# A change to a kernel

A Trainium2 kernel in raw Bass. Each change is traced through the code before it is run; then its result is given, and at the end why.

## The inputs

From the reference program:

~~~python
kernel_name = 'mk_seq_postln_d1_jaxref_r8_41ce86'
_drawn_inputs = setup_inputs
def setup_inputs(seed: int=0):
    np.random.seed(seed)
    _w = jnp.asarray
    def _L0_attn_setup():
        import jax, jax.numpy as jnp
        import numpy as np
        HEADS = 16
        DIM_HEAD = 64
        B, T, C = (4, 256, 128)
        def apply_rope(x):
            d = x.shape[-1]
            seq_len = x.shape[1]
            inv_freq = 1.0 / 10000.0 ** (jnp.arange(0, d, 2, dtype=jnp.float32) / d)
            pos = jnp.arange(seq_len, dtype=jnp.float32)
            ang = pos[:, None] * inv_freq[None, :]
            sin = jnp.sin(ang)[None]
            cos = jnp.cos(ang)[None]
            x1, x2 = (x[..., 0::2], x[..., 1::2])
            rot = jnp.stack([x1 * cos - x2 * sin, x1 * sin + x2 * cos], axis=-1)
            return rot.reshape(x.shape)
        key = jax.random.key(seed)
        ks = jax.random.split(key, 6)
        inner = HEADS * DIM_HEAD
        w = 0.02
        return {'x': jax.random.normal(ks[0], (B, T, C), dtype=jnp.float32), 'Wq': jax.random.normal(ks[1], (C, inner), dtype=jnp.float32) * w, 'Wk': jax.random.normal(ks[2], (C, inner), dtype=jnp.float32) * w, 'Wv': jax.random.normal(ks[3], (C, inner), dtype=jnp.float32) * w, 'Wo': jax.random.normal(ks[4], (inner, C), dtype=jnp.float32) * w, 'bo': jnp.zeros((C,), dtype=jnp.float32)}
    _L0_attn_in = _L0_attn_setup()
    def _L0_ffn_setup():
        import jax, jax.numpy as jnp
        import numpy as np
        B, S, H, E, K, I = (4, 256, 128, 8, 2, 512)
        GATE_EPS = 1e-06
        LN_EPS = 1e-05
        key = jax.random.key(seed)
        k0, k1, k2, k3 = jax.random.split(key, 4)
        x = jax.random.normal(k0, (B, S, H), jnp.float32)
        gate_w = jax.random.normal(k1, (E, H), jnp.float32) * np.float32(np.sqrt(2.0 / (H + E)))
        expert_bias = jnp.zeros((E,), jnp.float32)
        w_up = jax.random.normal(k2, (E, I, H), jnp.float32) * np.float32(np.sqrt(2.0 / (H + I)))
        w_down = jax.random.normal(k3, (E, H, I), jnp.float32) * np.float32(np.sqrt(2.0 / (H + I)))
        return {'x': x, 'gate_w': gate_w, 'expert_bias': expert_bias, 'w_up': w_up, 'w_down': w_down}
    _L0_ffn_in = _L0_ffn_setup()
    _d = {'L0_attn_x': _L0_attn_in['x'], 'L0_attn_Wq': _L0_attn_in['Wq'], 'L0_attn_Wk': _L0_attn_in['Wk'], 'L0_attn_Wv': _L0_attn_in['Wv'], 'L0_attn_Wo': _L0_attn_in['Wo'], 'L0_attn_bo': _L0_attn_in['bo'], 'L0_ffn_gate_w': _L0_ffn_in['gate_w'], 'L0_ffn_expert_bias': _L0_ffn_in['expert_bias'], 'L0_ffn_w_up': _L0_ffn_in['w_up'], 'L0_ffn_w_down': _L0_ffn_in['w_down']}
    _x0 = _d['L0_attn_x']
    _d['L0_attn_x'] = jax.random.normal(jax.random.fold_in(jax.random.key(seed), 1), (8, 512, 128), dtype=_x0.dtype)
    del _x0
    return _d
def setup_inputs(seed=0):
    import zlib
    import numpy as np
    out = dict(_drawn_inputs(seed))
    spreads = {'L0_attn_bo': (0.0, 0.1), 'L0_ffn_expert_bias': (0.0, 0.1)}
    factors = {'L0_attn_Wq': 8.0, 'L0_attn_Wk': 8.0}
    for name, (base, spread) in spreads.items():
        noise = np.random.default_rng([zlib.crc32(name.encode()), seed]).standard_normal(out[name].shape)
        drawn = base * np.exp(spread * noise) if base else spread * noise
        out[name] = jnp.asarray(drawn.astype(out[name].dtype))
    for name, factor in factors.items():
        out[name] = (out[name] * factor).astype(out[name].dtype)
    return out
~~~

## The kernel

This version passes the check below. Parts that the changes do not touch are left out, as marked.

~~~python
import concourse.bass as bass
from concourse import mybir
from contextlib import ExitStack
F32 = mybir.dt.float32
ALU = mybir.AluOpType
ACT = mybir.ActivationFunctionType
AX = mybir.AxisListType
P = 128
B, T, C = 8, 512, 128
D = 64
HEADS = 16
PAIRS = HEADS // 2
E, I = 8, 512
QB = T // P
NT = B * QB
IB = I // P
UNITS = B * PAIRS
BLK = 2 * QB
LAG = 3
K = 2
TILES = (B * T * K + E * (P - 1)) // P + 1
TILES += -TILES % 4
REGION = B * T + P
SPARE = E * REGION
Y0 = TILES * P
ROW = C + 2
XT = 4
LN_EPS = 1e-5
ROUTE = 26
POOL_SET = 16
MAGIC = 1.5 * 2.0 ** 23
I32 = mybir.dt.int32
GATE_EPS = 1e-6
NEG = -3.0e38
HUGE = 3.0e38
def build_block(nc, xT_h, x_h, wqkv_h, wo_h, bo_h, cos_h, sin_h, gate_h, ebias_h, wup_h, wdown_h, xrows, yrows, out_h):
    ctx = ExitStack()
    with ctx:
        def sb(name, shape, dtype=F32):
            return ctx.enter_context(nc.sbuf_tensor(name, shape, dtype))
        def ps(name):
            return ctx.enter_context(nc.psum_tensor(name, [P, 512], F32))
        def sem(name):
            return ctx.enter_context(nc.semaphore(name))
        ident = sb("ident", [P, P])
        causal = sb("causal", [P, T])
        cos_t = sb("cos_t", [P, T])
# ... lines 48 to 63 left out
        xs = [sb(f"xs{i}", [P, T]) for i in range(2)]
        wqkv = [sb(f"wqkv{i}", [P, 3 * P]) for i in range(2)]
        wo = [sb(f"wo{i}", [P, C]) for i in range(2)]
        qT = [sb(f"qT{i}", [P, T]) for i in range(2)]
        kM = [sb(f"kM{i}", [P, 2, T]) for i in range(2)]
        V = [sb(f"V{i}", [P, QB, P]) for i in range(2)]
        PT = [sb(f"PT{i}", [P, 2, QB, T]) for i in range(2)]
        OT = [sb(f"OT{i}", [P, T]) for i in range(2)]
        Sm = [sb(f"Sm{i}", [P, T]) for i in range(2)]
        Pr = [sb(f"Pr{i}", [P, T]) for i in range(4)]
        q_cos, q_rot, k_cos, k_rot = (sb(n, [P, T]) for n in ("q_cos", "q_rot", "k_cos", "k_rot"))
        nmax = sb("nmax", [P, BLK])
        rsum = sb("rsum", [P, BLK])
        rinv = sb("rinv", [P, BLK])
        st = sb("st", [P, QB, 6])
        mv = sb("mv", [P, QB, 2])
# ... lines 80 to 105 left out
        y_row = [sb(f"y_row{i}", [P, 1], I32) for i in range(XT)]
        y_weight = [sb(f"y_weight{i}", [P, 1]) for i in range(XT)]
        st2 = sb("st2", [P, NT, 6])
        mv2 = sb("mv2", [P, 2, NT, 2])
        sd2 = sb("sd2", [P, 2, NT])
        rstd2 = sb("rstd2", [P, 2, NT])
        SB = [ps("SB0"), ps("SB1")]
        TB = [ps("TB0"), ps("TB1")]
        QP, KP = ps("QP"), ps("KP")
        OB, YB = ps("OB"), ps("YB")
        XB, HB, GB, FB = [QP, KP], SB, TB, [OB, YB]
        consts_in = sem("consts_in")
        x_in = sem("x_in")
        xw_in = [sem("xw_in0"), sem("xw_in1")]
        wo_in = [sem("wo_in0"), sem("wo_in1")]
        pool_set = sem("pool_set")
        q_proj, k_proj, v_proj = sem("q_proj"), sem("k_proj"), sem("v_proj")
        q_read, k_read = sem("q_read"), sem("k_read")
        q_mul, k_mul = sem("q_mul"), sem("k_mul")
        q_ready, k_ready, v_ready = sem("q_ready"), sem("k_ready"), sem("v_ready")
        scored = sem("scored")
        maxed = sem("maxed")
# ... lines 128 to 133 left out
        o_ready = sem("o_ready")
        y_done = sem("y_done")
        y_added = sem("y_added")
# ... lines 137 to 167 left out
        def x_tile(b, i):
            return x_acc[:, bass.ds(b * QB + i, 1), :].rearrange("p a c -> p (a c)")
        def y_buf(b):
            flat = PT[b // 4][:, :, :, :].rearrange("p h b q -> p (h b q)")
            n = QB * K * C
            return flat[:, (b % 4) * n:(b % 4 + 1) * n].rearrange("p (t c) -> p t c", t=QB)
        block = ctx.enter_context(nc.Block())
        def wait(eng, semaphore, count):
            if not isinstance(count, int) or count > 0:
                eng.wait_ge(semaphore, count)
        def attention_units(eng, emit, peeled=4):
            for n in range(2):
                emit(n, n, n, 0, n == 0, False)
            with eng.Fori(1, PAIRS // 2) as t:
                for n in range(2):
                    emit(2 * t + n, n, None, 0, False, False)
            with eng.Fori(1, B - 1) as b:
                for n in range(peeled):
                    emit(PAIRS * b + n, n % 2, n, b, False, False)
                if peeled < PAIRS:
                    with eng.Fori(peeled // 2, PAIRS // 2) as t:
                        for n in range(2):
                            emit(PAIRS * b + 2 * t + n, n, None, b, False, False)
            for n in range(PAIRS):
                emit(PAIRS * (B - 1) + n, n % 2, n, B - 1, False, n == PAIRS - 1)
        def tiles(eng, emit):
            for n in range(XT):
                emit(n, n, n == 0, False)
            with eng.Fori(1, TILES // XT - 1) as t:
                for n in range(XT):
                    emit(XT * t + n, n, False, False)
            for n in range(XT):
                emit(TILES - XT + n, n, False, n == XT - 1)
        @block.sync
        def _(sp):
            def load_xw(u, p):
                wait(sp, v_proj, u - 1)
                batch, pair = u // PAIRS, u % PAIRS
                sp.dma_start(xs[p][:, :], xT_h[:, bass.ds(batch * T, T)]).then_inc(xw_in[p], 16)
                sp.dma_start(wqkv[p][:, :], wqkv_h[bass.ds(pair, 1), :, :].rearrange("a c n -> c (a n)")).then_inc(xw_in[p], 16)
            def attention_loads(u, p, n, batch, first, last):
                if first:
                    load_xw(0, 0)
                    for dst, src in ((cos_t, cos_h), (sin_t, sin_h), (bo_t, bo_h), (gate_t, gate_h), (ebias_t, ebias_h)):
                        sp.dma_start(dst[:, :], src).then_inc(consts_in, 16)
                    sp.dma_start(x_acc[:, :, :], x_h.rearrange("(t p) c -> p t c", p=P)).then_inc(x_in, 16)
                    sp.dma_start(wup[:, :], wup_h).then_inc(w_in, 16)
                    sp.dma_start(wdown[:, :, :], wdown_h).then_inc(w_in, 16)
                    sp.wait_ge(pad_set, 1)
                    sp.dma_start(xrows[SPARE:SPARE + P, :], pad_row[:, :]).then_inc(spare_sent, 16)
                if not last:
                    load_xw(u + 1, 1 - p)
                wait(sp, y_done, u - 1)
                sp.dma_start(wo[p][:, :], wo_h[bass.ds((u % PAIRS) * P, P), :]).then_inc(wo_in[p], 16)
            attention_units(sp, attention_loads)
            sp.wait_ge(rows_sent, 16 * B * QB * K)
            sp.wait_ge(pads_sent, 16 * E)
            sp.wait_ge(spare_sent, 16)
            sp.wait_ge(tables_ready, 1)
            def tile_loads(t, s, first, last):
                wait(sp, x_tr, t - XT + 1)
                wait(sp, meta_taken, t - XT + 1)
                row = sp.value_load(tile_row[0:1, bass.ds(t, 1)], min_val=0, max_val=SPARE)
                sp.dma_start(xt[s][:, :], xrows[bass.ds(row, P), :]).then_inc(xt_in[s], 16)
            tiles(sp, tile_loads)
            for s in range(XT):
                sp.wait_ge(ys_sent[s], 16 * (TILES // XT))
            y_v = yrows[Y0:Y0 + B * T * K, :].rearrange("(t p k) c -> p t (k c)", p=P, k=K)
            for b in range(B):
                sp.dma_start(y_buf(b), y_v[:, QB * b:QB * b + QB, :]).then_inc(y_in[b], 16)
            out_v = out_h.rearrange("(t p) c -> p t c", p=P)
            for b in range(B):
                sp.wait_ge(out_ready, b + 1)
                sp.dma_start(out_v[:, QB * b:QB * b + QB, :], f_acc[:, QB * b:QB * b + QB, :]).then_inc(out_sent, 16)
            sp.wait_ge(out_sent, 16 * B)
        @block.gpsimd
        def _(pool):
            for p in range(2):
                nc.gpsimd.memset(kM[p][:, :, :], 0.0).then_inc(pool_set, 1)
            nc.gpsimd.memset(ident[:, :], 0.0).then_inc(pool_set, 1)
            nc.gpsimd.memset(causal[:, :], 0.0).then_inc(pool_set, 1)
            nc.gpsimd.iota(order[:, :], pattern=[[-1, E]], base=E, channel_multiplier=0,
                           allow_small_or_imprecise_dtypes=True).then_inc(pool_set, 1)
            nc.gpsimd.memset(pad_row[:, :], 0.0).then_inc(pad_set, 1)
            nc.gpsimd.memset(before_t[:, :], 1.0).then_inc(pool_set, 1)
            nc.gpsimd.memset(ones_t[:, :], 1.0).then_inc(pool_set, 1)
            for dst, pattern, base, step in (
# ... lines 255 to 257 left out
                nc.gpsimd.iota(dst, pattern=pattern, base=base, channel_multiplier=step,
                               allow_small_or_imprecise_dtypes=True).then_inc(pool_set, 1)
            pool.wait_ge(pool_set, 13)
            nc.gpsimd.affine_select(out=before_t[:, :], in_=before_t[:, :], compare_op=ALU.is_gt, fill=0.0,
# ... lines 262 to 267 left out
            def rotate(u, p):
                pool.wait_ge(q_read, u + 1)
                nc.gpsimd.tensor_tensor(q_rot[:, :], q_rot[:, :], sin_t[:, :], ALU.mult).then_inc(q_mul, 1)
                wait(pool, scored, BLK * (u - 1))
                pool.wait_ge(q_mul, u + 1)
                nc.gpsimd.tensor_tensor(qT[p][:, :], q_cos[:, :], q_rot[:, :], ALU.add).then_inc(q_ready, 1)
                pool.wait_ge(k_read, u + 1)
                nc.gpsimd.tensor_tensor(k_rot[:, :], k_rot[:, :], sin_t[:, :], ALU.mult).then_inc(k_mul, 1)
                pool.wait_ge(k_mul, u + 1)
                for h in range(2):
                    half = slice(D * h, D * h + D)
                    nc.gpsimd.tensor_tensor(kM[p][half, h, :], k_cos[half, :], k_rot[half, :], ALU.add).then_inc(k_ready, 1)
            def send_rows(b, choices):
                for i, k in choices:
                    nc.gpsimd.indirect_dma_start(
                        out=xrows, out_offset=bass.IndirectOffsetOnAxis(ap=slot[:, i, k:k + 1], axis=0),
                        in_=pay[:, i, k, :], in_offset=None).then_inc(rows_sent, 16)
            def rows_ready(b):
                pool.wait_ge(slots_ready, b + 1)
                pool.wait_ge(pay_ready, b + 1)
            def attention(u, p, n, batch, first, last):
                if n == 4 and not (isinstance(batch, int) and batch == 0):
                    rows_ready(batch - 1)
                if n is not None and (n == 0 or n > 4):
                    if not (isinstance(batch, int) and batch == 0):
                        wait(pool, rows_sent, 16 * (QB * K * (batch - 1) + K * max(n - 4, 0)))
                rotate(u, p)
                if n is not None and n >= 4 and not (isinstance(batch, int) and batch == 0):
                    pool.wait_ge(k_ready, 2 * u + 2)
                    pool.sem_inc(rows_turn, 1)
                    send_rows(batch - 1, [(n - 4, 0), (n - 4, 1)])
# ... lines 299 to 303 left out
            for e in range(E):
                nc.gpsimd.indirect_dma_start(
                    out=xrows, out_offset=bass.IndirectOffsetOnAxis(ap=pad_slot[:, e:e + 1], axis=0),
                    in_=pad_row[:, :], in_offset=None).then_inc(pads_sent, 16)
            def send_y(t, s, first, last):
                pool.wait_ge(y_ready, t + 1)
                pool.sem_inc(y_turn, 1)
                nc.gpsimd.indirect_dma_start(
                    out=yrows, out_offset=bass.IndirectOffsetOnAxis(ap=y_row[s][:, :], axis=0),
                    in_=ys[s][:, :], in_offset=None).then_inc(ys_sent[s], 16)
            tiles(pool, send_y)
        @block.tensor
        def _(pe):
            def project_qk(u, p):
                pe.wait_ge(xw_in[p], 32 * (u // 2 + 1))
                wait(pe, v_ready, u)
                nc.tensor.matmul(QP[:, :], wqkv[p][:, 0:P], xs[p][:, :], start=True, stop=True).then_inc(q_proj, 1)
                wait(pe, k_read, u)
                nc.tensor.matmul(KP[:, :], wqkv[p][:, P:2 * P], xs[p][:, :], start=True, stop=True).then_inc(k_proj, 1)
            def project_v(u, p):
                pe.wait_ge(q_read, u + 1)
                for kb in range(QB):
                    last = nc.tensor.matmul(QP[:, kb * P:kb * P + P], xs[p][:, kb * P:kb * P + P],
                                            wqkv[p][:, 2 * P:3 * P], start=True, stop=True)
                last.then_inc(v_proj, 1)
            def score(u, p, j):
                g, h, qb = BLK * u + j, j // QB, j % QB
                wait(pe, maxed, g - 1)
                nc.tensor.matmul(SB[j % 2][:, 0:(qb + 1) * P], qT[p][:, qb * P:qb * P + P], kM[p][:, h, 0:(qb + 1) * P],
                                 start=True, stop=True).then_inc(scored, 1)
            def transpose(u, p, j):
                g, qb = BLK * u + j, j % QB
                pe.wait_ge(normed, g + 1)
                wait(pe, pt_ready, g - 1)
                for kb in range(qb + 1):
                    last = nc.tensor.transpose(TB[j % 2][:, kb * P:kb * P + P], Pr[j % 4][:, kb * P:kb * P + P], ident[:, :])
                last.then_inc(transposed, 1)
            def attend(u, p):
                pe.wait_ge(pt_ready, BLK * (u + 1))
                pe.wait_ge(v_ready, u + 1)
                wait(pe, o_ready, u)
                for kb in range(QB):
                    for h in range(2):
                        last = nc.tensor.matmul(OB[D * h:D * h + D, kb * P:T], V[p][:, kb, D * h:D * h + D],
                                                PT[p][:, h, kb, kb * P:T], start=(kb == 0), stop=(kb == QB - 1))
                last.then_inc(pv_done, 1)
            def project_out(u, p):
                pe.wait_ge(wo_in[p], 16 * (u // 2 + 1))
                pe.wait_ge(o_ready, u + 1)
                wait(pe, y_added, u)
                for i in range(QB):
                    last = nc.tensor.matmul(YB[:, i * P:i * P + P], OT[p][:, i * P:i * P + P], wo[p][:, :],
                                            start=True, stop=True)
                last.then_inc(y_done, 1)
            def transpose_x1(b, outputs):
                pe.wait_ge(x1_ready, b + 1)
                pe.wait_ge(o_ready, outputs)
                for i in range(QB):
                    last = nc.tensor.transpose(OB[:, i * P:i * P + P], pay[:, i, 0, 0:C], ident[:, :])
                last.then_inc(x1_tr, 1)
            def logits(b):
                pe.wait_ge(x1T_ready, b + 1)
                for i in range(QB):
                    last = nc.tensor.matmul(OB[:, i * E:i * E + E], x1T[:, i * P:i * P + P], gate_t[:, :],
                                            start=True, stop=True)
                last.then_inc(logits_done, 1)
            def rank(b, outputs):
                pe.wait_ge(chosen, b + 1)
                pe.wait_ge(o_ready, outputs)
                flat = cc[:, :, :].rearrange("p n e -> p (n e)")
                nc.tensor.matmul(OB[:, 0:QB * E], before_t[:, :], flat, start=True, stop=True)
                nc.tensor.matmul(OB[:, QB * E:2 * QB * E], ones_t[:, :], flat, start=True, stop=True).then_inc(ranked, 1)
            def attention(u, p, n, batch, first, last):
                route = n is not None and not (isinstance(batch, int) and batch == 0)
                if first:
                    project_qk(0, 0)
                    project_v(0, 0)
                    pe.wait_ge(pool_set, POOL_SET)
                pe.wait_ge(q_ready, u + 1)
                pe.wait_ge(k_ready, 2 * u + 2)
                for j in range(BLK):
                    score(u, p, j)
                    if j >= LAG:
                        transpose(u, p, j - LAG)
                    elif not first:
                        transpose(u - 1, 1 - p, BLK + j - LAG)
                    if j == 2 and not last:
                        project_qk(u + 1, 1 - p)
                    if route and n == 2 and j == 1:
                        logits(batch - 1)
                    if j == 4 and not first:
                        if route and n == 2:
                            pe.wait_ge(gate_sub, batch)
                        if route and n == 3:
                            pe.wait_ge(slots_ready, batch)
                        attend(u - 1, 1 - p)
                    if j == 6 and not last:
                        project_v(u + 1, 1 - p)
                    if route and n == 1 and j == 6:
                        transpose_x1(batch - 1, u)
                    if route and n == 2 and j == 6:
                        rank(batch - 1, u)
                    if j == 7 and not first:
                        project_out(u - 1, 1 - p)
            attention_units(pe, attention)
            u = UNITS - 1
            for j in range(BLK - LAG, BLK):
                transpose(u, 1, j)
            attend(u, 1)
# ... lines 413 to 417 left out
            def transpose_x(t, s):
                p = s % 2
                pe.wait_ge(xt_in[s], 16 * (t // XT + 1))
                nc.tensor.transpose(XB[p][:, 0:P], xt[s][:, 0:C], ident[:, :]).then_inc(x_tr, 1)
            def expert(t):
                return pe.value_load(tile_expert[0:1, bass.ds(t, 1)], min_val=0, max_val=E - 1)
            def up(t, s, e):
                p = s % 2
                pe.wait_ge(xT_ready, t + 1)
                nc.tensor.matmul(HB[p][:, :], xT[p][:, :], wup[:, bass.ds(e * I, I)], start=True, stop=True).then_inc(up_done, 1)
            def transpose_h(t, s):
                p = s % 2
                pe.wait_ge(gelu_done, t + 1)
                for ib in range(IB):
                    last = nc.tensor.transpose(GB[p][:, ib * P:ib * P + P], hid[p][:, ib * P:ib * P + P], ident[:, :])
                last.then_inc(h_tr, 1)
            def down(t, s, e):
                p = s % 2
                pe.wait_ge(hT_ready, t + 1)
                wait(pe, y_ready, t - 1)
                for ib in range(IB):
                    last = nc.tensor.matmul(FB[p][:, 0:C], hT[p][:, ib * P:ib * P + P],
                                            wdown[:, bass.ds(e * IB + ib, 1), :].rearrange("p a c -> p (a c)"),
                                            start=(ib == 0), stop=(ib == IB - 1))
                last.then_inc(down_done, 1)
            def ffn(t, s, first, last):
                if first:
                    pe.wait_ge(tables_ready, 1)
                    pe.wait_ge(w_in, 32)
                    pe.wait_ge(slots_ready, B)
                    pe.wait_ge(y_added, UNITS)
                    pe.wait_ge(v_ready, UNITS)
                    transpose_x(0, 0)
                e_up = expert(t)
# ... lines 452 to 461 left out
            for t in (TILES - 2, TILES - 1):
                down(t, t % XT, expert(t))
        @block.scalar
        def _(act):
            def copy_v(u, p):
                act.wait_ge(v_proj, u + 1)
                nc.scalar.activation(V[p][:, :, :], QP[:, :].rearrange("k (b f) -> k b f", b=QB), ACT.Copy).then_inc(v_ready, 1)
            def exp(u, p, j):
                g, qb = BLK * u + j, j % QB
                act.wait_ge(maxed, g + 1)
                wait(act, transposed, g - 3)
                n = (qb + 1) * P
                nc.scalar.activation(Pr[j % 4][:, 0:n], Sm[j % 2][:, 0:n], ACT.Exp, bias=nmax[:, j:j + 1], scale=-1.0,
                                     accum_out=rsum[:, j:j + 1]).then_inc(exped, 1)
            def copy_pt(u, p, j):
                h, qb = j // QB, j % QB
                act.wait_ge(transposed, BLK * u + j + 1)
                nc.scalar.activation(PT[p][:, h, 0:qb + 1, qb * P:qb * P + P],
                                     TB[j % 2][:, 0:(qb + 1) * P].rearrange("k (b q) -> k b q", q=P),
                                     ACT.Copy).then_inc(pt_ready, 1)
            def copy_o(u, p):
                act.wait_ge(pv_done, u + 1)
                nc.scalar.activation(OT[p][:, :], OB[:, :], ACT.Copy).then_inc(o_ready, 1)
            def root(b):
                act.wait_ge(eps_set, 1)
                act.wait_ge(var_ready, b + 1)
                nc.scalar.activation(sd[:, :], mv[:, :, 1], ACT.Sqrt, bias=eps_t[:, 0:1]).then_inc(sd_ready, 1)
            def copy_x1T(b):
                act.wait_ge(x1_tr, b + 1)
                nc.scalar.activation(x1T[:, :], OB[:, :], ACT.Copy).then_inc(x1T_ready, 1)
            def copy_rows(b):
                act.wait_ge(x1_ready, b + 1)
                nc.scalar.activation(pay[:, :, 1, 0:C], pay[:, :, 0, 0:C], ACT.Copy).then_inc(pay_ready, 1)
                nc.scalar.activation(x_acc[:, bass.ds(b * QB, QB), :], pay[:, :, 0, 0:C], ACT.Copy).then_inc(x1_kept, 1)
            def exp_logits(b):
                act.wait_ge(gate_sub, b + 1)
                nc.scalar.activation(wt[:, :, :], lg[:, :, :], ACT.Exp).then_inc(gate_exp, 1)
            def attention(u, p, n, batch, first, last):
                route = n is not None and not (isinstance(batch, int) and batch == 0)
                if first:
                    copy_v(0, 0)
                for j in range(BLK):
                    exp(u, p, j)
                    if j >= LAG:
                        copy_pt(u, p, j - LAG)
                    elif not first:
                        copy_pt(u - 1, 1 - p, BLK + j - LAG)
                    if j == 5 and not first:
                        copy_o(u - 1, 1 - p)
                    if j == 7 and not last:
                        copy_v(u + 1, 1 - p)
                    if route and (n, j) == (1, 1):
                        root(batch - 1)
                    if route and (n, j) == (1, 7):
                        copy_x1T(batch - 1)
                    if route and (n, j) == (2, 3):
                        exp_logits(batch - 1)
                    if route and (n, j) == (2, 5):
                        copy_rows(batch - 1)
            attention_units(act, attention)
            u = UNITS - 1
            for j in range(BLK - LAG, BLK):
                copy_pt(u, 1, j)
            copy_o(u, 1)
# ... lines 526 to 529 left out
            def copy_xT(t, s):
                act.wait_ge(x_tr, t + 1)
                nc.scalar.activation(xT[s % 2][:, :], XB[s % 2][:, 0:P], ACT.Copy).then_inc(xT_ready, 1)
            def ffn(t, s, first, last):
                if first:
                    copy_xT(0, 0)
                if not last:
                    copy_xT(t + 1, s + 1)
                act.wait_ge(up_done, t + 1)
                wait(act, h_tr, t - 1)
                nc.scalar.activation(hid[s % 2][:, :], HB[s % 2][:, :], ACT.Gelu).then_inc(gelu_done, 1)
            tiles(act, ffn)
            n_root = 0
            for k in range(B + 1):
                for n, b in ((0, k), (1, k - 1)):
                    if 0 <= b < B:
                        n_root += 1
                        act.wait_ge(var2, n_root)
                        nc.scalar.activation(sd2[:, n, QB * b:QB * b + QB], mv2[:, n, QB * b:QB * b + QB, 1],
                                             ACT.Sqrt).then_inc(root2, 1)
        @block.vector
        def _(dve):
            steps = [0]
            def done(ins):
                steps[0] += 1
                ins.then_inc(chain, 1)
                dve.wait_ge(chain, steps[0])
            swap = [i ^ 1 for i in range(32)]
            def rope_q(u):
                dve.wait_ge(q_proj, u + 1)
                wait(dve, q_ready, u)
                nc.vector.tensor_tensor(q_cos[:, :], QP[:, :], cos_t[:, :], ALU.mult)
                nc.vector.stream_shuffle(q_rot[:, :], QP[:, :], swap).then_inc(q_read, 1)
            def rope_k(u):
                dve.wait_ge(k_proj, u + 1)
                wait(dve, k_ready, 2 * u)
                nc.vector.tensor_tensor(k_cos[:, :], KP[:, :], cos_t[:, :], ALU.mult)
                nc.vector.stream_shuffle(k_rot[:, :], KP[:, :], swap).then_inc(k_read, 1)
            def mask_max(u, j):
                n = (j % QB + 1) * P
                nc.vector.tensor_tensor_reduce(out=Sm[j % 2][:, 0:n], in0=SB[j % 2][:, 0:n], in1=causal[:, T - n:T],
                                               scale=-0.125, scalar=HUGE, op0=ALU.add, op1=ALU.min,
                                               accum_out=nmax[:, j:j + 1]).then_inc(maxed, 1)
            def invert(u, j):
                dve.wait_ge(exped, BLK * u + j + 1)
                nc.vector.reciprocal(rinv[:, j:j + 1], rsum[:, j:j + 1]).then_inc(inverted, 1)
            def norm(u, j):
                n = (j % QB + 1) * P
                dve.wait_ge(inverted, BLK * u + j + 1)
                nc.vector.tensor_scalar(Pr[j % 4][:, 0:n], Pr[j % 4][:, 0:n], rinv[:, j:j + 1], None,
                                        ALU.mult).then_inc(normed, 1)
            def add_y(u):
                b = u // PAIRS
                tiles = x_acc[:, bass.ds(b * QB, QB), :]
                dve.wait_ge(y_done, u + 1)
                wait(dve, y_added, u)
                nc.vector.tensor_tensor(tiles, YB[:, :].rearrange("t (b c) -> t b c", b=QB), tiles,
                                        ALU.add).then_inc(y_added, 1)
            def over_e(t):
                return t[:, :].unsqueeze(2).to_broadcast([P, QB, E])
            def over_t(t):
                return t[:, :].unsqueeze(1).to_broadcast([P, QB, E])
            def linked(b, i, ins):
                ins.then_inc(route_step, 1)
                dve.wait_ge(route_step, ROUTE * b + i)
            def read_stats(b):
                for i in range(QB):
                    last = nc.vector.bn_stats(st[:, i, :], x_tile(b, i))
                last.then_inc(stats_done, 1)
            def sum_stats(b):
                for i in range(QB):
                    last = nc.vector.bn_aggr(mv[:, i, :], st[:, i, :])
                last.then_inc(var_ready, 1)
            def norm_x1(b):
                dve.wait_ge(sd_ready, b + 1)
                linked(b, 1, nc.vector.reciprocal(rstd[:, :], sd[:, :]))
                wait(dve, rows_sent, 16 * QB * K * b)
                for i in range(QB):
                    last = nc.vector.tensor_scalar(pay[:, i, 0, 0:C], x_tile(b, i), mv[:, i, 0:1], rstd[:, i:i + 1],
                                                   ALU.subtract, ALU.mult)
                last.then_inc(x1_ready, 1)
            def shift_logits(b):
                dve.wait_ge(logits_done, b + 1)
                linked(b, 2, nc.vector.tensor_tensor(lg[:, :, :], OB[:, 0:QB * E].rearrange("p (n e) -> p n e", e=E),
                                                     over_t(ebias_t), ALU.add))
                linked(b, 3, nc.vector.tensor_reduce(m1[:, :], lg[:, :, :], AX.X, ALU.max))
                nc.vector.tensor_tensor(lg[:, :, :], lg[:, :, :], over_e(m1), ALU.subtract).then_inc(gate_sub, 1)
            def pick(b, i, weights, best, chosen):
                linked(b, i, nc.vector.tensor_reduce(best[:, :], weights[:, :, :], AX.X, ALU.max))
                linked(b, i + 1, nc.vector.tensor_tensor(chosen[:, :, :], weights[:, :, :], over_e(best), ALU.is_equal))
                linked(b, i + 2, nc.vector.tensor_tensor(chosen[:, :, :], chosen[:, :, :], over_t(order), ALU.mult))
                linked(b, i + 3, nc.vector.tensor_reduce(s1[:, :], chosen[:, :, :], AX.X, ALU.max))
                linked(b, i + 4, nc.vector.tensor_tensor(chosen[:, :, :], chosen[:, :, :], over_e(s1), ALU.is_equal))
            def first_choice(b):
                dve.wait_ge(gate_exp, b + 1)
                linked(b, 4, nc.vector.tensor_reduce(s1[:, :], wt[:, :, :], AX.X, ALU.add))
                linked(b, 5, nc.vector.reciprocal(s1[:, :], s1[:, :]))
                linked(b, 6, nc.vector.tensor_tensor(wt[:, :, :], wt[:, :, :], over_e(s1), ALU.mult))
                pick(b, 7, wt, m1, c1)
            def second_choice(b):
                linked(b, 12, nc.vector.scalar_tensor_tensor(out=w2[:, :, :], in0=c1[:, :, :], scalar=-2.0,
                                                             in1=wt[:, :, :], op0=ALU.mult, op1=ALU.add))
                pick(b, 13, w2, m2, c2)
                nc.vector.tensor_tensor(cc[:, :, :], c1[:, :, :], c2[:, :, :], ALU.add).then_inc(chosen, 1)
                linked(b, 18, nc.vector.scalar_tensor_tensor(out=den[:, :], in0=m1[:, :], scalar=GATE_EPS, in1=m2[:, :],
                                                             op0=ALU.add, op1=ALU.add))
                linked(b, 19, nc.vector.reciprocal(den[:, :], den[:, :]))
                for k, best in ((0, m1), (1, m2)):
                    nc.vector.tensor_tensor(pay[:, :, k, C], best[:, :], den[:, :], ALU.mult)
            def find_slots(b):
                dve.wait_ge(ranked, b + 1)
                linked(b, 20, nc.vector.tensor_copy(before_n[:, 0, :], next_row[:, :]))
# ... lines 642 to 653 left out
            def attention(u, p, n, batch, first, last):
                route = n is not None and not (isinstance(batch, int) and batch == 0)
                if first:
                    dve.wait_ge(consts_in, 16 * 5)
                    rope_q(0)
                    rope_k(0)
                    dve.wait_ge(x_in, 16)
                    done(nc.vector.tensor_tensor(x_acc[:, :, :], x_acc[:, :, :],
                                                 bo_t[:, :].unsqueeze(1).to_broadcast([P, NT, C]), ALU.add))
                    nc.vector.memset(eps_t[:, :], LN_EPS).then_inc(eps_set, 1)
                    dve.wait_ge(pool_set, POOL_SET)
                for j in range(BLK):
                    at = (n, j) if route else None
                    if at == (1, 1):
                        dve.wait_ge(y_added, u - 1)
                    if at == (1, 2):
                        dve.wait_ge(stats_done, batch)
                    dve.wait_ge(scored, BLK * u + j + 1)
                    before = (u, j - 2) if j >= 2 else None if first else (u - 1, BLK + j - 2)
                    if before:
                        invert(*before)
                    mask_max(u, j)
                    if before:
                        norm(*before)
                    if j == 3 and not last:
                        rope_q(u + 1)
                    if j == 4 and not last:
                        rope_k(u + 1)
                    if j == 0 and not (isinstance(u, int) and u < 2):
                        add_y(u - 2)
                    for place, step in (((1, 1), read_stats), ((1, 2), sum_stats), ((1, 4), norm_x1), ((2, 2), shift_logits),
                                        ((2, 4), first_choice), ((2, 5), second_choice), ((3, 1), find_slots)):
                        if at == place:
                            step(batch - 1)
            attention_units(dve, attention)
            for j in (BLK - 2, BLK - 1):
                invert(UNITS - 1, j)
                norm(UNITS - 1, j)
            add_y(UNITS - 2)
            add_y(UNITS - 1)
            dve.wait_ge(y_added, UNITS)
            read_stats(B - 1)
            dve.wait_ge(stats_done, B)
# ... lines 697 to 707 left out
            def by_expert(t):
                return t[0:1, 0:E].unsqueeze(1).to_broadcast([1, TILES, E])
            def by_tile(t):
                return t[0:1, :].unsqueeze(2).to_broadcast([1, TILES, E])
# ... lines 712 to 725 left out
            def take_meta(t, s):
                wait(dve, ys_sent[s], 16 * (t // XT))
                dve.wait_ge(xt_in[s], 16 * (t // XT + 1))
                nc.vector.tensor_tensor(y_row[s][:, :], xt[s][:, C + 1:C + 2], pad_id[:, bass.ds(t, 1)], ALU.max)
                nc.vector.tensor_copy(y_weight[s][:, :], xt[s][:, C:C + 1]).then_inc(meta_taken, 1)
            def ffn(t, s, first, last):
                if not (isinstance(t, int) and t < 1):
                    copy_hT(t - 1, (s - 1) % XT)
                    take_meta(t - 1, (s - 1) % XT)
                if not (isinstance(t, int) and t < 2):
                    weight_y(t - 2, (s - 2) % XT)
            def copy_hT(t, s):
                dve.wait_ge(h_tr, t + 1)
                nc.vector.tensor_copy(hT[s % 2][:, :], GB[s % 2][:, :]).then_inc(hT_ready, 1)
            def weight_y(t, s):
                dve.wait_ge(meta_taken, t + 1)
                dve.wait_ge(down_done, t + 1)
                nc.vector.tensor_scalar(ys[s][:, :], FB[s % 2][:, 0:C], y_weight[s][:, :], None, ALU.mult).then_inc(y_ready, 1)
            tiles(dve, ffn)
            copy_hT(TILES - 1, XT - 1)
# ... lines 746 to 748 left out
            def stats2(n, b):
                for i in range(QB * b, QB * b + QB):
                    last = nc.vector.bn_stats(st2[:, i, :], f_acc[:, i, :])
                done(last)
                for i in range(QB * b, QB * b + QB):
                    last = nc.vector.bn_aggr(mv2[:, n, i, :], st2[:, i, :])
                done(last)
                nc.vector.tensor_scalar(mv2[:, n, QB * b:QB * b + QB, 1], mv2[:, n, QB * b:QB * b + QB, 1], LN_EPS, None,
                                        ALU.add).then_inc(var2, 1)
            def norm2(n, b, roots):
                dve.wait_ge(root2, roots)
                done(nc.vector.reciprocal(rstd2[:, n, QB * b:QB * b + QB], sd2[:, n, QB * b:QB * b + QB]))
                for i in range(QB * b, QB * b + QB):
                    last = nc.vector.tensor_scalar(f_acc[:, i, :], f_acc[:, i, :], mv2[:, n, i, 0:1], rstd2[:, n, i:i + 1],
                                                   ALU.subtract, ALU.mult)
                return last
# ... lines 765 to 781 left out
def rope_tables():
    import numpy as np
    inv_freq = (np.float32(1.0) / np.float32(10000.0) ** (np.arange(0, D, 2, dtype=np.float32) / np.float32(D))).astype(np.float32)
    ang = (np.arange(T, dtype=np.float32)[None, :] * inv_freq[:, None]).astype(np.float32)
    sign = np.array([-1.0, 1.0], np.float32)[:, None]
    cos = np.tile(np.repeat(np.cos(ang), 2, axis=0), (2, 1))
    sin = np.tile((np.sin(ang)[:, None, :] * sign).reshape(D, T), (2, 1))
    return np.ascontiguousarray(cos, np.float32), np.ascontiguousarray(sin, np.float32)
def kernel(**inputs):
# ... lines 791 to 812 left out
    args = [nc.dram_tensor(k, v.shape, mybir.dt.from_np(v.dtype), kind="ExternalInput").ap() for k, v in arrays.items()]
    args.append(nc.dram_tensor("xrows", (SPARE + P, ROW), F32, kind="Internal").ap())
    args.append(nc.dram_tensor("yrows", (Y0 + B * T * K, C), F32, kind="Internal").ap())
    out = nc.dram_tensor("out_0", (B * T, C), F32, kind="ExternalOutput").ap()
# ... lines 817 to 820 left out
~~~

## The check

Each version is built for the chip and then run in the instruction-level simulator with its race detector on. The run must end, and the outputs must be finite and agree with the reference within bounds. A version can fail by a data race, a semaphore race, a deadlock, NaN or inf, wrong values, a read of memory that it has not written, or a refusal by the build. The simulator fills memory that was never written with NaN and refuses most reads of bytes that still belong to an earlier tile.

## Change 1, to the kernel above

~~~diff
--- before.py
+++ after.py
@@ -16,7 +16,7 @@
 IB = I // P
 UNITS = B * PAIRS
 BLK = 2 * QB
-LAG = 3
+LAG = 4
 K = 2
 TILES = (B * T * K + E * (P - 1)) // P + 1
 TILES += -TILES % 4
@@ -25,6 +25,7 @@
 Y0 = TILES * P
 ROW = C + 2
 XT = 4
+QJ, KJ, VJ, AJ, YJ = 0, 2, 5, 5, 7
 LN_EPS = 1e-5
 ROUTE = 26
 POOL_SET = 16
@@ -69,8 +70,8 @@
         V = [sb(f"V{i}", [P, QB, P]) for i in range(2)]
         PT = [sb(f"PT{i}", [P, 2, QB, T]) for i in range(2)]
         OT = [sb(f"OT{i}", [P, T]) for i in range(2)]
-        Sm = [sb(f"Sm{i}", [P, T]) for i in range(2)]
-        Pr = [sb(f"Pr{i}", [P, T]) for i in range(4)]
+        Sm = [sb(f"Sm{i}", [P, T]) for i in range(4)]
+        Pr = [sb(f"Pr{i}", [P, T]) for i in range(BLK)]
         q_cos, q_rot, k_cos, k_rot = (sb(n, [P, T]) for n in ("q_cos", "q_rot", "k_cos", "k_rot"))
         nmax = sb("nmax", [P, BLK])
         rsum = sb("rsum", [P, BLK])
@@ -109,11 +110,11 @@
         mv2 = sb("mv2", [P, 2, NT, 2])
         sd2 = sb("sd2", [P, 2, NT])
         rstd2 = sb("rstd2", [P, 2, NT])
-        SB = [ps("SB0"), ps("SB1")]
+        SB = [ps(f"SB{i}") for i in range(4)]
         TB = [ps("TB0"), ps("TB1")]
-        QP, KP = ps("QP"), ps("KP")
-        OB, YB = ps("OB"), ps("YB")
-        XB, HB, GB, FB = [QP, KP], SB, TB, [OB, YB]
+        AB = ps("AB")
+        OB = ps("OB")
+        XB, HB, GB, FB = [AB, SB[3]], SB[0:2], TB, [OB, SB[2]]
         consts_in = sem("consts_in")
         x_in = sem("x_in")
         xw_in = [sem("xw_in0"), sem("xw_in1")]
@@ -314,34 +315,35 @@
             tiles(pool, send_y)
         @block.tensor
         def _(pe):
-            def project_qk(u, p):
+            def project_q(u, p):
                 pe.wait_ge(xw_in[p], 32 * (u // 2 + 1))
                 wait(pe, v_ready, u)
-                nc.tensor.matmul(QP[:, :], wqkv[p][:, 0:P], xs[p][:, :], start=True, stop=True).then_inc(q_proj, 1)
-                wait(pe, k_read, u)
-                nc.tensor.matmul(KP[:, :], wqkv[p][:, P:2 * P], xs[p][:, :], start=True, stop=True).then_inc(k_proj, 1)
+                nc.tensor.matmul(AB[:, :], wqkv[p][:, 0:P], xs[p][:, :], start=True, stop=True).then_inc(q_proj, 1)
+            def project_k(u, p):
+                pe.wait_ge(q_read, u + 1)
+                nc.tensor.matmul(AB[:, :], wqkv[p][:, P:2 * P], xs[p][:, :], start=True, stop=True).then_inc(k_proj, 1)
             def project_v(u, p):
-                pe.wait_ge(q_read, u + 1)
+                pe.wait_ge(k_read, u + 1)
                 for kb in range(QB):
-                    last = nc.tensor.matmul(QP[:, kb * P:kb * P + P], xs[p][:, kb * P:kb * P + P],
+                    last = nc.tensor.matmul(AB[:, kb * P:kb * P + P], xs[p][:, kb * P:kb * P + P],
                                             wqkv[p][:, 2 * P:3 * P], start=True, stop=True)
                 last.then_inc(v_proj, 1)
             def score(u, p, j):
                 g, h, qb = BLK * u + j, j // QB, j % QB
-                wait(pe, maxed, g - 1)
-                nc.tensor.matmul(SB[j % 2][:, 0:(qb + 1) * P], qT[p][:, qb * P:qb * P + P], kM[p][:, h, 0:(qb + 1) * P],
+                wait(pe, maxed, g - 3)
+                nc.tensor.matmul(SB[j % 4][:, 0:(qb + 1) * P], qT[p][:, qb * P:qb * P + P], kM[p][:, h, 0:(qb + 1) * P],
                                  start=True, stop=True).then_inc(scored, 1)
             def transpose(u, p, j):
                 g, qb = BLK * u + j, j % QB
                 pe.wait_ge(normed, g + 1)
                 wait(pe, pt_ready, g - 1)
                 for kb in range(qb + 1):
-                    last = nc.tensor.transpose(TB[j % 2][:, kb * P:kb * P + P], Pr[j % 4][:, kb * P:kb * P + P], ident[:, :])
+                    last = nc.tensor.transpose(TB[j % 2][:, kb * P:kb * P + P], Pr[j][:, kb * P:kb * P + P], ident[:, :])
                 last.then_inc(transposed, 1)
             def attend(u, p):
                 pe.wait_ge(pt_ready, BLK * (u + 1))
                 pe.wait_ge(v_ready, u + 1)
-                wait(pe, o_ready, u)
+                wait(pe, y_added, u)
                 for kb in range(QB):
                     for h in range(2):
                         last = nc.tensor.matmul(OB[D * h:D * h + D, kb * P:T], V[p][:, kb, D * h:D * h + D],
@@ -350,14 +352,13 @@
             def project_out(u, p):
                 pe.wait_ge(wo_in[p], 16 * (u // 2 + 1))
                 pe.wait_ge(o_ready, u + 1)
-                wait(pe, y_added, u)
                 for i in range(QB):
-                    last = nc.tensor.matmul(YB[:, i * P:i * P + P], OT[p][:, i * P:i * P + P], wo[p][:, :],
+                    last = nc.tensor.matmul(OB[:, i * P:i * P + P], OT[p][:, i * P:i * P + P], wo[p][:, :],
                                             start=True, stop=True)
                 last.then_inc(y_done, 1)
             def transpose_x1(b, outputs):
                 pe.wait_ge(x1_ready, b + 1)
-                pe.wait_ge(o_ready, outputs)
+                pe.wait_ge(y_added, outputs)
                 for i in range(QB):
                     last = nc.tensor.transpose(OB[:, i * P:i * P + P], pay[:, i, 0, 0:C], ident[:, :])
                 last.then_inc(x1_tr, 1)
@@ -369,14 +370,15 @@
                 last.then_inc(logits_done, 1)
             def rank(b, outputs):
                 pe.wait_ge(chosen, b + 1)
-                pe.wait_ge(o_ready, outputs)
+                pe.wait_ge(y_added, outputs)
                 flat = cc[:, :, :].rearrange("p n e -> p (n e)")
                 nc.tensor.matmul(OB[:, 0:QB * E], before_t[:, :], flat, start=True, stop=True)
                 nc.tensor.matmul(OB[:, QB * E:2 * QB * E], ones_t[:, :], flat, start=True, stop=True).then_inc(ranked, 1)
             def attention(u, p, n, batch, first, last):
                 route = n is not None and not (isinstance(batch, int) and batch == 0)
                 if first:
-                    project_qk(0, 0)
+                    project_q(0, 0)
+                    project_k(0, 0)
                     project_v(0, 0)
                     pe.wait_ge(pool_set, POOL_SET)
                 pe.wait_ge(q_ready, u + 1)
@@ -387,23 +389,25 @@
                         transpose(u, p, j - LAG)
                     elif not first:
                         transpose(u - 1, 1 - p, BLK + j - LAG)
-                    if j == 2 and not last:
-                        project_qk(u + 1, 1 - p)
-                    if route and n == 2 and j == 1:
+                    if j == QJ and not last:
+                        project_q(u + 1, 1 - p)
+                    if j == KJ and not last:
+                        project_k(u + 1, 1 - p)
+                    if route and (n, j) == (2, 1):
+                        transpose_x1(batch - 1, u - 1)
+                    if route and (n, j) == (2, 4):
                         logits(batch - 1)
-                    if j == 4 and not first:
+                    if route and (n, j) == (3, 2):
+                        rank(batch - 1, u - 1)
+                    if j == AJ and not first:
                         if route and n == 2:
                             pe.wait_ge(gate_sub, batch)
                         if route and n == 3:
                             pe.wait_ge(slots_ready, batch)
                         attend(u - 1, 1 - p)
-                    if j == 6 and not last:
+                    if j == VJ and not last:
                         project_v(u + 1, 1 - p)
-                    if route and n == 1 and j == 6:
-                        transpose_x1(batch - 1, u)
-                    if route and n == 2 and j == 6:
-                        rank(batch - 1, u)
-                    if j == 7 and not first:
+                    if j == YJ and not first:
                         project_out(u - 1, 1 - p)
             attention_units(pe, attention)
             u = UNITS - 1
@@ -465,13 +469,13 @@
         def _(act):
             def copy_v(u, p):
                 act.wait_ge(v_proj, u + 1)
-                nc.scalar.activation(V[p][:, :, :], QP[:, :].rearrange("k (b f) -> k b f", b=QB), ACT.Copy).then_inc(v_ready, 1)
+                nc.scalar.activation(V[p][:, :, :], AB[:, :].rearrange("k (b f) -> k b f", b=QB), ACT.Copy).then_inc(v_ready, 1)
             def exp(u, p, j):
                 g, qb = BLK * u + j, j % QB
                 act.wait_ge(maxed, g + 1)
-                wait(act, transposed, g - 3)
+                wait(act, transposed, g - BLK + 1)
                 n = (qb + 1) * P
-                nc.scalar.activation(Pr[j % 4][:, 0:n], Sm[j % 2][:, 0:n], ACT.Exp, bias=nmax[:, j:j + 1], scale=-1.0,
+                nc.scalar.activation(Pr[j][:, 0:n], Sm[j % 4][:, 0:n], ACT.Exp, bias=nmax[:, j:j + 1], scale=-1.0,
                                      accum_out=rsum[:, j:j + 1]).then_inc(exped, 1)
             def copy_pt(u, p, j):
                 h, qb = j // QB, j % QB
@@ -506,17 +510,17 @@
                         copy_pt(u, p, j - LAG)
                     elif not first:
                         copy_pt(u - 1, 1 - p, BLK + j - LAG)
-                    if j == 5 and not first:
+                    if j == AJ + 1 and not first:
                         copy_o(u - 1, 1 - p)
-                    if j == 7 and not last:
+                    if j == VJ + 1 and not last:
                         copy_v(u + 1, 1 - p)
-                    if route and (n, j) == (1, 1):
+                    if route and (n, j) == (1, 3):
                         root(batch - 1)
-                    if route and (n, j) == (1, 7):
+                    if route and (n, j) == (2, 2):
                         copy_x1T(batch - 1)
-                    if route and (n, j) == (2, 3):
+                    if route and (n, j) == (2, 6):
                         exp_logits(batch - 1)
-                    if route and (n, j) == (2, 5):
+                    if route and (n, j) == (3, 0):
                         copy_rows(batch - 1)
             attention_units(act, attention)
             u = UNITS - 1
@@ -558,16 +562,16 @@
             def rope_q(u):
                 dve.wait_ge(q_proj, u + 1)
                 wait(dve, q_ready, u)
-                nc.vector.tensor_tensor(q_cos[:, :], QP[:, :], cos_t[:, :], ALU.mult)
-                nc.vector.stream_shuffle(q_rot[:, :], QP[:, :], swap).then_inc(q_read, 1)
+                nc.vector.tensor_tensor(q_cos[:, :], AB[:, :], cos_t[:, :], ALU.mult)
+                nc.vector.stream_shuffle(q_rot[:, :], AB[:, :], swap).then_inc(q_read, 1)
             def rope_k(u):
                 dve.wait_ge(k_proj, u + 1)
                 wait(dve, k_ready, 2 * u)
-                nc.vector.tensor_tensor(k_cos[:, :], KP[:, :], cos_t[:, :], ALU.mult)
-                nc.vector.stream_shuffle(k_rot[:, :], KP[:, :], swap).then_inc(k_read, 1)
+                nc.vector.tensor_tensor(k_cos[:, :], AB[:, :], cos_t[:, :], ALU.mult)
+                nc.vector.stream_shuffle(k_rot[:, :], AB[:, :], swap).then_inc(k_read, 1)
             def mask_max(u, j):
                 n = (j % QB + 1) * P
-                nc.vector.tensor_tensor_reduce(out=Sm[j % 2][:, 0:n], in0=SB[j % 2][:, 0:n], in1=causal[:, T - n:T],
+                nc.vector.tensor_tensor_reduce(out=Sm[j % 4][:, 0:n], in0=SB[j % 4][:, 0:n], in1=causal[:, T - n:T],
                                                scale=-0.125, scalar=HUGE, op0=ALU.add, op1=ALU.min,
                                                accum_out=nmax[:, j:j + 1]).then_inc(maxed, 1)
             def invert(u, j):
@@ -576,14 +580,14 @@
             def norm(u, j):
                 n = (j % QB + 1) * P
                 dve.wait_ge(inverted, BLK * u + j + 1)
-                nc.vector.tensor_scalar(Pr[j % 4][:, 0:n], Pr[j % 4][:, 0:n], rinv[:, j:j + 1], None,
+                nc.vector.tensor_scalar(Pr[j][:, 0:n], Pr[j][:, 0:n], rinv[:, j:j + 1], None,
                                         ALU.mult).then_inc(normed, 1)
             def add_y(u):
                 b = u // PAIRS
                 tiles = x_acc[:, bass.ds(b * QB, QB), :]
                 dve.wait_ge(y_done, u + 1)
                 wait(dve, y_added, u)
-                nc.vector.tensor_tensor(tiles, YB[:, :].rearrange("t (b c) -> t b c", b=QB), tiles,
+                nc.vector.tensor_tensor(tiles, OB[:, :].rearrange("t (b c) -> t b c", b=QB), tiles,
                                         ALU.add).then_inc(y_added, 1)
             def over_e(t):
                 return t[:, :].unsqueeze(2).to_broadcast([P, QB, E])
@@ -675,14 +679,14 @@
                     mask_max(u, j)
                     if before:
                         norm(*before)
-                    if j == 3 and not last:
+                    if j == QJ + 1 and not last:
                         rope_q(u + 1)
-                    if j == 4 and not last:
+                    if j == KJ + 1 and not last:
                         rope_k(u + 1)
                     if j == 0 and not (isinstance(u, int) and u < 2):
                         add_y(u - 2)
-                    for place, step in (((1, 1), read_stats), ((1, 2), sum_stats), ((1, 4), norm_x1), ((2, 2), shift_logits),
-                                        ((2, 4), first_choice), ((2, 5), second_choice), ((3, 1), find_slots)):
+                    for place, step in (((1, 1), read_stats), ((1, 2), sum_stats), ((1, 5), norm_x1), ((2, 5), shift_logits),
+                                        ((2, 7), first_choice), ((3, 0), second_choice), ((3, 3), find_slots)):
                         if at == place:
                             step(batch - 1)
             attention_units(dve, attention)
~~~

### Trace

1. The hunks in order.
 - `LAG` goes 3 to 4. `QJ, KJ, VJ, AJ, YJ` = 0, 2, 5, 5, 7.
 - `Sm` goes 2 to 4 buffers; `Pr` 4 to 8.
 - PSUM: `SB` has 4 banks, `TB` 2, `AB` replaces `QP`/`KP`, `OB` absorbs `YB`. `XB`, `HB`, `FB` are remapped.
 - PE: `project_q`, `project_k`, `project_v` share `AB`. `score` waits `maxed` g-3. `attend`, `transpose_x1` and `rank` wait `y_added`; `project_out` drops that wait and writes `OB`. Routing steps move.
 - ACT: `exp` waits `transposed` g-7; the copies and routing steps move.
 - DVE: operands are renamed; `rope_q` at j=1, `rope_k` at j=3; routing steps move.

2. Space. PSUM is 4+2+1+1 = 8 full banks, the size the Trainium skill's PSUM page gives. SBUF grows by 2·2 KiB + 4·2 KiB = 12 KiB per partition; the declarations are partly left out, so the total cannot be formed.

3. Does `AB` lose data between Q, K and V?
 - Prologue: `project_q(0)` signals `q_proj`=1 and `rope_q(0)` reads. `project_k(0)` waits `q_read`≥1, and `project_v(0)` waits `k_read`≥1. `project_q(1)` at j=0 of unit 0 waits `v_ready`≥1, set by `copy_v(0)`.
 - Unit u: `project_q(u+1)` waits `v_ready` u+1; `project_k` waits `q_read` u+2, given on the shuffle, the second of the two in-order `AB` reads; `project_v` waits `k_read` u+2.
 - Each write follows the previous reader, so one bank suffices.

4. Can that chain stall? PE j=2 needs `rope_q` at DVE j=1, which needs score 1, issued earlier on PE, and `q_ready` u+1, already met before the unit's scores. PE j=5 needs `rope_k` at DVE j=3, fed by `k_proj` from PE j=2. ACT j=6 `copy_v` needs `project_v` from PE j=5. Every edge points backwards.

5. `SB[j % 4]`: `wait(pe, maxed, g - 3)` means masks 0..g-4 are finished. For g=4 the wait is 1, so mask 0 has left SB[0]. For g=3 the count is 0 and the bank is fresh. 8 is a multiple of 4, so slots line up between units.

6. `Sm[j % 4]`: mask g overwrites exp g-4's input. Before it, `invert` of g-2 waits `exped` ≥ g-1, so exp g-2 is finished, hence g-4. Closed.

7. `Pr[j]` with 8 slots: exp g overwrites the tile of g-8. `wait(act, transposed, g - BLK + 1)` is ≥ g-7, so transpose g-8 is complete, and that waited for `normed`. At g=8 the wait is 1. `rsum` and `nmax` keep 8 columns, whose readers lie behind the same chain.

8. Does LAG 4 keep `TB` safe and live? Transpose (u,j) runs at PE step j+4; its norm runs at DVE step j+2. It waits `pt_ready` ≥ g-1, and copy g-2 sits at ACT step j+2. The leftovers 4..7 run at steps 0..3 of the next unit, before `attend` at j=5 asks `pt_ready` 8u. The tails use `range(BLK - LAG, BLK)`, four transposes and four copies. Consistent.

9. `OB` in an ordinary unit u.
 - `attend(u-1)` waits `y_added` ≥ u-1, so `add_y(u-2)` has read the bank; that is DVE j=0.
 - `copy_o(u-1)` waits `pv_done`; `project_out(u-1)` at j=7 waits `o_ready` ≥ u, so the overwrite follows the copy. The removed `y_added` wait is implied by attend's.
 - `add_y(u-1)` runs in unit u+1, j=0. Unit 1 makes `attend(0)` wait 0, then `add_y(0)` runs in unit 2.
 - At the end `attend(63)` waits `y_added` 63, given by the DVE tail's `add_y(62)`, whose `y_done` 63 came at the last unit's j=7.

10. `OB` in routing, batch 1, units 9, 10, 11.
 - Unit 9: stats at j=1 after `y_added` 8; aggregation j=2; `root` ACT j=3; `norm_x1` DVE j=5.
 - Unit 10: `transpose_x1` PE j=1 waits `x1_ready` 1 and `y_added` 9 (`add_y(8)`, DVE j=0). `copy_x1T` ACT j=2. `logits` PE j=4 waits `x1T_ready`, so the transposed data has been read. `shift_logits` DVE j=5. `attend(9)` waits `gate_sub` 1, after `linked` step 2 has read `OB`.
 - DVE j=5 needs score 5, issued before that attend, so no cycle. `exp_logits` ACT j=6 feeds `first_choice` DVE j=7; ACT j=6 needs only PE j≤6 and DVE j≤6.
 - Unit 11: `second_choice` DVE j=0; `rank` PE j=2 waits `chosen` 1 and `y_added` 10 (`add_y(9)`, same DVE step, earlier). `find_slots` DVE j=3; `attend(10)` waits `slots_ready` 1. The body of `find_slots` is partly left out.

11. Do the moved routing steps break Pool or `pay`? Pool needs `slots_ready` and `pay_ready` at n=4; these now come from DVE (3,3) and ACT (3,0). Neither needs Pool's unit-4 rotation: `rope_q` there waits only for unit 3's `q_ready`. The `route_step` order stays 1, 2, 3, 4..11, 12 onward. The ACT copy of columns 0:C and the DVE write of column C touch different bytes. All new places have n≤3, inside the four peeled units.

12. `V[1-p]` is rewritten by `copy_v(u+1)` at ACT j=6 while `attend(u-1)` read it at PE j=5. In the j=5 code attend precedes `project_v`, the Trainium skill's TensorE page says matmuls complete in program order, and `copy_o` has waited `pv_done` first on ACT. `PT` reuse by copy (u,0) comes after `copy_o(u-2)`. Closed.

13. FFN banks. `AB` is free by `v_ready` UNITS. `SB[3]` and `SB[2]` were last read by masks 7 and 6 of the last unit; PE's final transposes waited `normed`, which follows through `exped` and `maxed`. `OB` is free by `slots_ready` B. `XB`, `HB`, `GB` and `FB` name eight distinct banks. Part of `ffn` is left out and unchanged.

14. The PE and ACT tail lines after the last attend and copy are left out; `transpose_x1` and `rank` called there with a `y_added` target of at most UNITS can be met by `add_y(UNITS - 1)`. New operands are PSUM reads by DVE and ACT and PSUM writes by PE, one PSUM input each: legal.

15. Forecast: the riskiest access is the shared `OB`, closed by `wait(pe, y_added, u)` in `attend` with `gate_sub` and `slots_ready`; no fault was met, so a pass is expected.

Verdict before the run: it passes the check (chance of passing: 90 in 100).

### Result

The version passed the check.

## Why change 1 passed

A near version failed with a data race:

~~~text
RaceCondition: Single-core race (core 0)
WRITE(V0) without proper synchronization with prior op READ(V0) which is PE instruction #56, but this WRITE is only synchronized with PE instructions through #55.
Prior Instruction I-1170 :  PE Matmult wait:S[v_ready]>=1 out=[dt.float32@OB_set:[[512, 64], [1, 512]]] in=[dt.float32@PT0_set:[[4096, 128], [1, 512]], dt.float32@V0_set:[[512, 128], [1, 64]]] start_tensor_calc=True stop_tensor_calc=False tile_size=(128, 64) tile_position=(0, 0) 
[cut]
~~~

From that version to this one:

~~~diff
--- before.py
+++ after.py
@@ -26,5 +26,5 @@
 ROW = C + 2
 XT = 4
-QJ, KJ, VJ, AJ, YJ = 0, 2, 4, 5, 7
+QJ, KJ, VJ, AJ, YJ = 0, 2, 5, 5, 7
 LN_EPS = 1e-5
 ROUTE = 26
@@ -400,6 +400,4 @@
                     if route and (n, j) == (3, 2):
                         rank(batch - 1, u - 1)
-                    if j == VJ and not last:
-                        project_v(u + 1, 1 - p)
                     if j == AJ and not first:
                         if route and n == 2:
@@ -408,4 +406,6 @@
                             pe.wait_ge(slots_ready, batch)
                         attend(u - 1, 1 - p)
+                    if j == VJ and not last:
+                        project_v(u + 1, 1 - p)
                     if j == YJ and not first:
                         project_out(u - 1, 1 - p)
@@ -511,8 +511,8 @@
                     elif not first:
                         copy_pt(u - 1, 1 - p, BLK + j - LAG)
+                    if j == AJ + 1 and not first:
+                        copy_o(u - 1, 1 - p)
                     if j == VJ + 1 and not last:
                         copy_v(u + 1, 1 - p)
-                    if j == AJ + 1 and not first:
-                        copy_o(u - 1, 1 - p)
                     if route and (n, j) == (1, 3):
                         root(batch - 1)
~~~

The riskiest reuse is `V`, which has two buffers. In unit u, `attend(u-1)` reads `V[1-p]` and `copy_v(u+1)` overwrites it.

At least two things order them here. On PE, `attend` precedes `project_v` at j=5, so `v_proj` is raised after the last attend matmul; the Trainium skill says matmuls complete in program order. On ACT, `copy_o(u-1)` waits `pv_done` before `copy_v(u+1)` at j=6.

The near version had `VJ` = 4: `project_v` ran before attend, and `copy_v`, at ACT j=5, preceded `copy_o` at j=6. The printed read is `attend(0)`'s first matmul (`v_ready` >= 1, `PT0`, `V0`). The writing instruction is cut off, but `copy_v` is the only printed writer of `V`, so it is `copy_v(2)` in unit 1. It is ordered only through PE #55, which by a count of the PE instructions is the last j=5 transpose, the one that ACT's `copy_pt` awaits. Read #56 is the next PE instruction, with nothing holding the write back.

The rule is that a write on another engine must wait on something raised after the reader. The message says that this write is only synchronized with PE instructions through #55, and the code shows the missing order. The original kernel had attend at j=4 and `project_v` at j=6, with `copy_o` at 5 and `copy_v` at 7. `OB`, which now also takes the output projection, is kept by `wait(pe, y_added, u)` in `attend`.

On a chip. No chip run of this version is shown, and a pass in the simulator leaves that open.

The trace in hindsight. Step 12 decided it: it names the `V[1-p]` overwrite and gives two orders that close it, attend before `project_v` on PE and `copy_o`'s `pv_done` wait on ACT. Recounted, `maxed` g-3, `transposed` g-7, `pt_ready` 8u and the routing counts for units 9 to 11 all stand. Step 15 ranked `OB` as riskiest, while the near version broke at `V`. Steps 10, 13 and 14 touch left-out parts of `find_slots` and `ffn` and the tails, and step 2's SBUF total could not be formed; the pass settles these for the build and simulator.

To carry over. When a software-pipelined schedule moves a projection and its copy-out, check that the copy's wait is raised after the last reader of the double buffer it overwrites, on the new program order of both engines.
